# A change to a kernel

A Trainium2 kernel in raw Bass. Each change is traced through the code before it is run; then its result is given, and at the end why.

## The inputs

From the reference program:

~~~python
kernel_name = 'mk_adaln_attn_ffn_d1_seqx_r4_95f5b3'
~~~

The reference program's inputs, by name, type and shape:

~~~text
x: float32 [64, 64, 256]
condB_deltat: float32 [64]
itok_B_0_2: int32 [64]
L0_cond_amplitudes: float32 [64]
L0_cond_frequencies: float32 [64]
L0_attn_W_qkv: float32 [768, 256]
L0_attn_W_o: float32 [256, 256]
L0_attn_log_gamma: float32 [16]
L0_cond2_W1: float32 [256, 64]
L0_cond2_b1: float32 [64]
L0_cond2_v: float32 [64]
L0_ffn_clip_x: float32 [1]
L0_ffn_clip_down: float32 [1]
L0_ffn_w_gate: float32 [704, 256]
L0_ffn_w_up: float32 [704, 256]
L0_ffn_w_down: float32 [256, 704]
~~~

## The kernel

This version passes the check below. Parts that the changes do not touch are left out, as marked.

~~~python
from contextlib import ExitStack
import numpy as np
import concourse.bass as bass
from concourse import mybir
ALU = mybir.AluOpType
ACT = mybir.ActivationFunctionType
AX = mybir.AxisListType
F32 = mybir.dt.float32
F32R = mybir.dt.float32r
BF16 = mybir.dt.bfloat16
I32 = mybir.dt.int32
I8 = mybir.dt.int8
P = 128
B, S, D = 64, 64, 256
NH, DK = 16, 16
NA = 64
NI = 704
TOK = B * S
DC = D // P
HC = NH // DC
QR = HC // 2
HW = D // 2
PP = 4
TG = PP * P
G = TOK // TG
NPAIR = TOK // P
IC = -(-NI // P)
LAST = IC - 1
IH = NI - LAST * P
# ... lines 30 to 47 left out
def build(nc, x, x_t, row, kinds, cols, w_qkv_t, w_o_t, w_o, w1, w_gate, w_up, w_down, out):
    x_g = x.rearrange("b s d -> (b s) d").rearrange("(g p q) d -> g q p d", p=PP, q=P)
    out_u = out.rearrange("(c p) (n t) -> n p c t", p=P, t=512)
    xt_g = x_t.rearrange("(c p) (g t) -> g p c t", p=P, t=TG)
# ... lines 52 to 54 left out
    with ExitStack() as ctx:
        def sb(name, shape, dt=F32):
            return ctx.enter_context(nc.sbuf_tensor(name, shape, dt))
        def sem(name):
            return ctx.enter_context(nc.semaphore(name))
        psum = ctx.enter_context(nc.psum_tensor("psum", [P, 8 * 512], F32))
        bank = [psum[:, 512 * i:512 * i + 512] for i in range(8)]
# ... lines 62 to 66 left out
        qblk = carve(DC * 2 * TG).rearrange("p (c h t) -> p c h t", c=DC, h=2)
        vpad = carve(PP * 512).rearrange("p (n k) -> p n k", n=PP)
        dec = carve(DC * QR * 512).rearrange("p (c r n k) -> p c r n k", c=DC, r=QR, n=PP)
        x1T = carve(DC * TG).rearrange("p (c t) -> p c t", c=DC)
        kT = carve(DC * TG).rearrange("p (c t) -> p c t", c=DC)
        ksq = carve(DC * TG).rearrange("p (c k) -> p c k", c=DC)
        xres = carve(PP * D).rearrange("p (n d) -> p n d", n=PP)
        x1 = [carve(PP * D).rearrange("p (n d) -> p n d", n=PP) for _ in range(2)]
        xrot_flat = carve(DC * TG)
# ... lines 76 to 79 left out
        tanhT = carve(TG // 2)
        mask_t = carve(PP * S).rearrange("p (n l) -> p n l", n=PP)
        rot_flat = carve(2 * TG)
# ... lines 83 to 85 left out
        y_all = carve(DC * TG).rearrange("p (c t) -> p c t", c=DC)
# ... lines 87 to 93 left out
        pooledT = pooled[:, :].rearrange("p (c t) -> p c t", c=DC)
        at_raw = [0]
        def raw(rows, cols, dt=F32):
            n = rows * cols * (1 if dt == I8 else 4) // 4
            at_raw[0] += n
            return pooled[:, at_raw[0] - n:at_raw[0]].bitcast(dt).rearrange("p (r d) -> p r d", r=rows)
# ... lines 100 to 106 left out
        xq = xq_mem[:, :].rearrange("p (c t) -> p c t", c=DC)
# ... lines 108 to 115 left out
        cs_rows = sb("cs_rows", [P, 2, TG])
# ... lines 117 to 119 left out
        yT, yT_lo = sb("yT", [P, DC, TG], F32R), sb("yT_lo", [P, DC, TG], F32R)
        xT, xT_lo = sb("xT", [P, DC, TG], F32R), sb("xT_lo", [P, DC, TG], F32R)
# ... lines 122 to 129 left out
        gT = [sb(f"guT{i}", [P, DC, NI], BF16) for i in range(2)]
# ... lines 131 to 133 left out
        identb = sb("identb", [P, P], BF16)
# ... lines 135 to 142 left out
        cs = sb("cs", [P, 2, NPAIR])
        lg = sb("lg", [P, 5, NH])
        clip_s = sb("clip_s", [P, 3, 2])
        steps = sb("steps", [P, S])
        cnt = sb("cnt", [P, NPAIR])
        base_n = sb("base_n", [P, 5])
# ... lines 149 to 155 stand in the diff
        d_amax = sb("d_amax", [P, 3, DC])
        gu_x = sb("gu_x", [P, 2, IC])
        q8 = sb("q8", [P, 2, DC * 512], I8)
        silu = sb("silu", [P, 4, 512])
        early_ints = silu[:, :, :].rearrange("p u k -> p (u k)").bitcast(BF16)
        gu_ints = [early_ints[:, i * IC * D:(i + 1) * IC * D].rearrange("p (r d) -> p r d", r=IC) for i in range(2)]
# ... lines 162 to 167 stand in the diff
        k_col = sb("k_col", [P, IC])
        table = sb("table", [P, 1])
        h8 = silu[:, :, :].rearrange("p u k -> p (u k)").bitcast(I8)[:, 0:U * 512].rearrange("p (u k) -> p u k", k=512)
        h8_flat = h8.rearrange("p u k -> p (u k)")
        ld_row, ld_cols, ld_q, ld_k, ld_v, ld_o, ld_small, ld_d = (
            sem(n) for n in ("ld_row", "ld_cols", "ld_q", "ld_k", "ld_v", "ld_o", "ld_small", "ld_d"))
        x0_in, cs1_ok, csr_tr, csr_ok = sem("x0_in"), sem("cs1_ok"), sem("csr_tr"), sem("csr_ok")
        ld_gu = [sem("ld_gate"), sem("ld_up")]
        xin_in, xres_in, x1_out = sem("xin_in"), sem("xres_in"), sem("x1_out")
        pool_c, dve_c, act_c = sem("pool_chain"), sem("dve_chain"), sem("act_chain")
        consts = sem("consts")
        base_ok = sem("base_ok")
        zeros = sem("zeros")
        kinds_f = sem("kinds_f")
        mask_c, masks_on = sem("mask_chain"), sem("masks_on")
        xl_ok, yl_ok, wl_ok = sem("xl_ok"), sem("yl_ok"), sem("wl_ok")
        v_rep_ok = sem("v_rep_ok")
        w_ok, wk_ok = sem("w_ok"), sem("wk_ok")
        cs_ok, cs_tr, csT_ok, cs_out, cs_in = (sem(n) for n in ("cs_ok", "cs_tr", "csT_ok", "cs_out", "cs_in"))
        ang_ok, trig_ok, pow_ok = sem("ang_ok"), sem("trig_ok"), sem("pow_ok")
        lg_abs, lg_exp, lg_one, lg_ln, lg_ok = (sem(n) for n in ("lg_abs", "lg_exp", "lg_one", "lg_ln", "lg_ok"))
        dec_arg, dec_exp, dec_ok = sem("dec_arg"), sem("dec_exp"), sem("dec_ok")
        g_sc_ok, d_sc_ok = [sem("gate_sc_ok"), sem("up_sc_ok")], sem("d_sc_ok")
        rot_c, rot_left, rot_half, rot_done = sem("rot_chain"), sem("rot_left"), sem("rot_half"), sem("rot_done")
        xT_tr, xT_ok = sem("xT_tr"), sem("xT_ok")
        k_mm, kT_ok, q_mm, q_ok, pmask_ok = (sem(n) for n in ("k_mm", "kT_ok", "q_mm", "q_ok", "pmask_ok"))
        ksq_ok, var_mm, v_mm, v_ok = (sem(n) for n in ("ksq_ok", "var_mm", "v_mm", "v_ok"))
        attn_c, cond_c = sem("attn_chain"), sem("cond_chain")
        s_mm, dec_done, y_mm, yT_ok, o_mm, x1_done = (sem(n) for n in ("s_mm", "dec_done", "y_mm", "yT_ok", "o_mm", "x1_done"))
        x1T_tr, x1T0_ok, x1T1_ok, w1_mm, tanh_ok, sv_mm = (sem(n) for n in ("x1T_tr", "x1T0_ok", "x1T1_ok", "w1_mm", "tanh_ok", "sv_mm"))
        rs_ok, tables_ok = sem("rs_ok"), sem("tables_ok")
        ld_o_rows, w1o_mm, w1o_ok, gu_w_ok, y_act, y_dve = (sem(n) for n in ("ld_o_rows", "w1o_mm", "w1o_ok", "gu_w_ok", "y_act", "y_dve"))
        s_sub, ex_ok, p_ok, p_tr, pT_ok, pl_mm, pl_cp, pl_ok = (sem(n) for n in ("s_sub", "ex_ok", "p_ok", "p_tr", "pT_ok", "pl_mm", "pl_cp", "pl_ok"))
        gu_int, gu_tr, gu_ok, d_int, d_tr, dT_ok = (
            sem(n) for n in ("gu_int", "gu_tr", "gu_ok", "d_int", "d_tr", "dT_ok"))
        gate_w_ok, gx_ok = sem("gate_w_ok"), sem("gx_ok")
        xm_ok, xm_all, xs_ok = sem("xm_ok"), sem("xm_all"), sem("xs_ok")
        q8_ok, xq_ok, xq0_ok, g_mm, u_mm, silu_ok = (sem(n) for n in ("q8_ok", "xq_ok", "xq0_ok", "g_mm", "u_mm", "silu_ok"))
# ... lines 206 to 211 stand in the diff
        block = ctx.enter_context(nc.Block())
        SMALL = 16 * 2
        S_BANK = [4, 5, 6, 7]
        NS = DC * QR
        Y_BANK = [[bank[4], bank[5]], [bank[6], bank[7]]]
        K_BANK, Q_BANK, V_BANK = bank[0:2], bank[2:4], bank[0:2]
        scratch = bank[0].rearrange("q (i k) -> q i k", k=PP * NH)
# ... lines 219 to 225 stand in the diff
            return bank[3] if c < G - 1 else bank[2]
# ... lines 227 to 235 stand in the diff
            return Y_BANK[half][b][:, 0:D].rearrange("q (c n t) -> q c n t", c=DC, n=2)
        def y_part(y, b, half):
            return y[:, :, :].rearrange("q c (n b t) -> q b c n t", n=PP, b=2)[:, b, :, 2 * half:2 * half + 2, :]
        def gate_bank(v):
            return psum[:, 2048 * (v % 2):2048 * (v % 2) + span(v)]
        def up_bank(v):
            return psum[:, 2048 * (v % 2) + 1024:2048 * (v % 2) + 1024 + span(v)]
# ... lines 243 to 282 left out
        def _(sp):
# ... lines 284 to 287 left out
            sp.dma_start(x1[1][:, :, :], x_g[0]).then_inc(x0_in, 16)
# ... lines 289 to 301 left out
            def rows(g):
                sp.wait_ge(rot_done, g)
                sp.dma_start(xinT, xt_g[g]).then_inc(xin_in, 16)
            def cosines(g):
                for k in range(2):
                    sp.dma_start(cs_rows[:, k, :], cs_dram[k, bass.ds(TG * g, TG)].partition_broadcast(P)).then_inc(cs_in, 16)
# ... lines 308 to 317 left out
            rows(2)
            cosines(2)
            for g in range(1, G):
                residuals(g)
                if g + 2 < G:
                    rows(g + 2)
# ... lines 324 to 326 left out
            for u in range(2 * NB):
                if u == 0:
                    sp.wait_ge(x1_out, 16 * G)
                    sp.wait_ge(xq0_ok, DC)
                else:
                    sp.wait_ge(q8_ok, u)
                sp.dma_start(pooledT[:, :, 512 * u:512 * u + 512], x1_u[u]).then_inc(x1_in_ok[u], 16)
            for u in range(2 * NB - 3):
                sp.wait_ge(fin_ok, DC * u + DC)
                sp.dma_start(out_u[u], pooledT[:, :, 512 * u:512 * u + 512]).then_inc(out_ok, 16)
            def last_out(u, c):
                sp.dma_start(out_u[u][:, c:c + 1, :], pooledT[:, c:c + 1, 512 * u:512 * u + 512]).then_inc(out_ok, 16)
# ... lines 339 to 352 left out
        def _(pool):
            count = [0]
            def link(ins):
                count[0] += 1
                ins.then_inc(pool_c, 1)
                pool.wait_ge(pool_c, count[0])
# ... lines 359 to 362 left out
            link(pool.affine_select(out=ident[:, :], in_=ident[:, :], compare_op=ALU.not_equal, fill=1.0, base=0,
                                    pattern=[[-1, P]], channel_multiplier=1))
            link(pool.affine_select(out=hmask[:, :], in_=hmask[:, :], compare_op=ALU.is_ge, fill=0.0, base=0,
                                    pattern=[[-DK, HC]], channel_multiplier=1))
            link(pool.affine_select(out=hmask[:, :], in_=hmask[:, :], compare_op=ALU.is_ge, fill=0.0, base=DK - 1,
                                    pattern=[[DK, HC]], channel_multiplier=-1))
            for b in range(2):
                half = slice(S * b, S * b + S)
                link(pool.iota(steps[half, :], pattern=[[1, S]], base=0, channel_multiplier=-1,
                               allow_small_or_imprecise_dtypes=True))
            link(pool.memset(base[:, :, :], 1.0))
# ... lines 374 to 418 left out
            for b in range(2):
                half = slice(S * b, S * b + S)
                link(pool.affine_select(out=base[half, 0, :], in_=base[half, 0, :], compare_op=ALU.is_ge, fill=0.0, base=0,
                                        pattern=[[-1, S]], channel_multiplier=1))
                link(pool.affine_select(out=base[half, 1, :], in_=base[half, 1, :], compare_op=ALU.is_ge, fill=0.0, base=0,
                                        pattern=[[1, S]], channel_multiplier=-1))
                link(pool.affine_select(out=base[half, 2, :], in_=base[half, 2, :], compare_op=ALU.not_equal, fill=0.0, base=0,
# ... lines 426 to 433 left out
                    rotate(g + 2)
                allowed(g)
            def widen_rows(i, k):
                pool.wait_ge(q8_ok, i)
                pool.tensor_copy(xq[:, :, 512 * i:512 * i + 512], q8[:, k, :].rearrange("p (c t) -> p c t", c=DC)).then_inc(xq_ok, 1)
# ... lines 439 to 445 stand in the diff
                    if n == 1 and v == 0:
                        pool.wait_ge(x1_out, 16 * G)
                    if is_lent(n, v):
                        pool.wait_ge(up_ok, lent(n, v))
                        pool.tensor_tensor(hid_step(n, v), up_tile(n, v), silu_tile(n, v), ALU.mult).then_inc(hl_ok, 1)
# ... lines 451 to 458 left out
            lent_tile = pooledT[:, 1, TOK - 1536:TOK - 1024]
            pool.tensor_tensor(lent_tile, silu_3[:, 0:512], lent_tile, ALU.add).then_inc(fin_pool, 1)
        @block.scalar
        def _(act):
# ... lines 463 to 466 left out
            act.activation(wT[:, 0, :, :], raw_qkv[:, :, 0:D], ACT.Copy).then_inc(w_ok, 1)
            act.wait_ge(lg_abs, 2)
            act.activation(lg[:, 2, :], lg[:, 1, :], ACT.Exp, scale=-1.0).then_inc(lg_exp, 1)
            count = [0]
            def link(ins):
                count[0] += 1
                ins.then_inc(act_c, 1)
                act.wait_ge(act_c, count[0])
            def integers(raw, ints_8, ints, inv, signal):
                for r in range(raw.shape[1]):
                    ins = act.activation(ints_8[:, r, :], raw[:, r, :], ACT.Identity, scale=inv[:, r:r + 1])
                link(ins)
                act.activation(ints, ints_8, ACT.Copy).then_inc(signal, 1)
            def gate_weights_last():
                act.wait_ge(gu_tr, 2)
                act.activation(gT[0][:, 1, :], gu_bank(0, 1)[:, 0:NI], ACT.Copy).then_inc(gate_w_ok, 1)
            def down_weights(part):
                act.wait_ge(d_tr, 1)
                if part == 0:
                    act.activation(dT[:, 0:4, :], bank[0][:, :].bitcast(BF16), ACT.Copy).then_inc(dT_ok, 1)
                    return
                last_rows = bank[1][:, :].bitcast(BF16)
                act.activation(dT[:, 4, :], last_rows[:, 0:D], ACT.Copy).then_inc(dT_ok, 1)
                for b in range(2):
                    half = slice(IH * b, IH * b + IH)
                    act.activation(dT[half, LAST, :], last_rows[half, D:2 * D], ACT.Copy).then_inc(dT_ok, 1)
            def k_copies(g, k):
                act.wait_ge(k_mm, DC * g + k + 1)
                act.activation(ksq[:, k, :], K_BANK[k][:, :], ACT.Square).then_inc(ksq_ok, 1)
                act.activation(kT[:, k, :], K_BANK[k][:, :], ACT.Copy).then_inc(kT_ok, 1)
            def q_copies(g, c):
                act.wait_ge(q_mm, DC * g + c + 1)
                for odd in range(2):
                    act.activation(qblk[:, c, odd, :], Q_BANK[c][:, :], ACT.Identity, scale=pmask[:, odd:odd + 1]).then_inc(q_ok, 1)
            def y_copy(g, half):
                act.wait_ge(y_mm, 2 * g + half + 1)
                if g == G - 1:
                    act.activation(y_part(y_all, 0, half), y_psum(0, half), ACT.Copy).then_inc(y_act, 1)
                for b in range(2):
                    if g == G - 1 and b == 1:
                        act.wait_ge(y_dve, half + 1)
                    act.activation(y_part(yT, b, half), y_psum(b, half), ACT.Copy).then_inc(yT_ok, 1)
            def next_x(g):
                act.wait_ge(rot_done, g + 1)
                act.wait_ge(v_mm, 2 * g)
                for k in range(DC):
                    act.activation(xT[:, k, :], xrotT[:, k, :], ACT.Copy).then_inc(xT_ok, 1)
            def x1_columns(c, k):
                act.wait_ge(x1T_tr, DC * c + k + 1)
                act.wait_ge(x1_out, 16 * c)
                act.activation(x1T[:, k, :], x1T_bank(c)[k][:, :], ACT.Copy).then_inc((x1T0_ok, x1T1_ok)[k], 1)
            def weights_t(c):
                act.wait_ge(p_tr, c + 1)
                act.activation(pT[:, :, :].rearrange("p q j -> p (q j)"), pT_bank(c)[:, 0:PP * S], ACT.Copy).then_inc(pT_ok, 1)
            def hidden_tanh(c):
                act.wait_ge(w1_mm, c + 1)
                act.activation(tanhT, w1_bank(c)[:, 0:TG // 2], ACT.Tanh, bias=b1_col[:, 0:1]).then_inc(tanh_ok, 1)
            def exponents(c):
                act.wait_ge(s_sub, c + 1)
                act.activation(ex[:, :, :], sm[:, :, :], ACT.Exp).then_inc(ex_ok, 1)
# ... lines 527 to 536 stand in the diff
                if k:
                    act.wait_ge(xT_tr, k + 1)
                if k == 0:
                    act.wait_ge(lg_one, 1)
                    act.activation(lg[:, 3, :], lg[:, 2, :], ACT.Ln).then_inc(lg_ln, 1)
                    act.wait_ge(xT_tr, 1)
                act.activation(xT[:, k, :], bank[6 + k][:, :], ACT.Copy).then_inc(xT_ok, 1)
# ... lines 544 to 546 left out
            for k in range(2):
                act.activation(cs_rows[:, k, :], bank[4 + k][:, :], ACT.Copy).then_inc(csr_ok, 1)
            act.wait_ge(ld_v, 16)
            act.activation(wT[:, 2, :, :], raw_qkv[:, :, 2 * D:3 * D], ACT.Copy).then_inc(w_ok, 1)
            act.wait_ge(ld_o, 16)
            act.activation(woT[:, :, :], raw_o, ACT.Copy).then_inc(w_ok, 1)
# ... lines 553 to 555 left out
            act.activation(cs_T[:, :], bank[4][0:2 * NPAIR, 0:P], ACT.Copy).then_inc(csT_ok, 1)
# ... lines 557 to 560 left out
            for g in range(G):
# ... lines 562 to 571 left out
                if g >= 2:
                    pooled_rows(c - 1)
# ... lines 574 to 598 left out
                if g == 1:
                    act.activation(clip_s[:, 0, :], clip, ACT.Exp, scale=-1.0).then_inc(lg_exp, 1)
# ... lines 601 to 603 left out
                    act.wait_ge(g_sc_ok[0], 1)
                    integers(raw_gu[0], gu_8[0], gu_ints[0], g_inv[:, 0, :], gu_int)
            down_weights(1)
            down_weights(0)
            exponents(G - 1)
            weights_t(G - 1)
# ... lines 610 to 624 stand in the diff
            for n in range(NB):
                for v in range(V):
                    act.wait_ge(g_mm, V * n + v + 1)
                    if V * n + v >= len(silus):
                        made(act, *before(n, v, len(silus)))
                    act.activation(silu_tile(n, v), gate_bank(v), ACT.Silu, scale=gu_x[:, 0, v:v + 1]).then_inc(silu_ok, 1)
                    if is_lent(n, v):
                        act.wait_ge(u_mm, V * n + v + 1)
                        if lent(n, v) > len(ups):
                            act.wait_ge(hl_ok, lent(n, v) - len(ups))
                        act.activation(up_tile(n, v), up_bank(v), ACT.Copy).then_inc(up_ok, 1)
# ... lines 636 to 638 left out
            act.activation(h8[:, 1, :], hid[:, 1, :], ACT.Identity, scale=k_col[:, 0:1]).then_inc(h8_act, 1)
            for n in range(NB):
                for v in range(V):
# ... lines 642 to 645 left out
                    act.activation(h8_flat[:, 1024 * v:1024 * v + span(v)], hid_step(n, v), ACT.Identity,
                                   scale=k_col[:, v:v + 1]).then_inc(h8_act, 1)
            wait_squeezed(act, NB - 1, V - 2)
            act.activation(hid_q[:, U * NB - 3:U * NB - 1, 0:512], h8[:, 2 * V - 4:2 * V - 2, :], ACT.Copy).then_inc(hq_act, 1)
            act.wait_ge(dc_ok, 1)
            act.wait_ge(d_mm, 4 * (NB - 1))
            act.activation(silu_3[:, 0:512], bank[4 * ((NB - 2) % 2) + 3][:, :], ACT.Identity, scale=d_col[:, 1:2]).then_inc(scaled, 1)
        @block.tensor
        def _(pe):
            pe.wait_ge(consts, 1)
            def parts(o, n, hi, lo, w_hi, w_lo, low_ready, signal, stationary_w):
                def mm(w, x, k, start=False, stop=False):
                    return pe.matmul(o, w(k), x(k), start=start, stop=stop) if stationary_w else pe.matmul(o, x(k), w(k), start=start, stop=stop)
                for k in range(n):
                    mm(w_hi, hi, k, start=(k == 0))
                    mm(w_lo, hi, k)
                low_ready()
                for k in range(n):
                    last = mm(w_hi, lo, k, stop=(k == n - 1))
                if signal is not None:
                    last.then_inc(signal, 1)
            def scores(g, c):
# ... lines 668 to 673 left out
                for p in range(PP):
                    for b in range(2):
                        t = p * P + b * S
                        for r in range(QR):
                            if c == 1 and p == 0 and b == 0:
                                pe.wait_ge(dec_done, NS * g + r + 1)
                            rows = slice(32 * r, 32 * r + 32)
                            mm = pe.matmul(bank[S_BANK[r]][S * b:S * b + S, p * P:p * P + P], kT[rows, c, t:t + S], qblk[rows, c, :, t:t + S],
                                           start=True, stop=True)
                            if p == PP - 1 and b == 1:
                                mm.then_inc(s_mm, 1)
            def values(g, half, i, c):
# ... lines 686 to 690 left out
                for odd in range(2):
                    for b in range(2):
                        rows = slice(S * b, S * b + S)
                        for r in range(QR):
                            at_v = (c * QR + r) * 64 + odd * 32
                            last = pe.matmul(Y_BANK[half][b][32 * r:32 * r + 32, at_y:at_y + S], vpad[rows, p, at_v:at_v + 32],
                                             dec[rows, c, r, p, odd * S:odd * S + S], start=(odd == 0), stop=(odd == 1))
                if i == 1 and c == DC - 1:
                    last.then_inc(y_mm, 1)
# ... lines 700 to 704 left out
                    pe.wait_ge(q_ok, 2 * DC * (g + 1) + 2)
                tokens = slice(p * P, p * P + P)
                parts(o_bank(g, p // 2)[:, (p % 2) * D:(p % 2) * D + D], DC, lambda c: yT[:, c, tokens], lambda c: yT_lo[:, c, tokens],
                      lambda c: woT[:, c, :], lambda c: woT_lo[:, c, :], lambda: pe.wait_ge(yl_ok, 4 * g + 2 * (p // 2) + 2), o_mm if p % 2 else None, False)
            def pool_tokens(c):
                pe.wait_ge(pT_ok, c + 1)
# ... lines 711 to 723 stand in the diff
                    pe.wait_ge(q_ok, 2 * DC * (c + 1) + 2 * DC)
                else:
# ... lines 726 to 731 stand in the diff
            def weights_turn(c):
                pe.wait_ge(p_ok, c + 1)
                if c < G - 2:
                    pe.wait_ge(x1T0_ok, c + 2)
                elif c == G - 2:
                    pe.wait_ge(yl_ok, 4 * (G - 1) + 2)
                else:
                    pe.wait_ge(s_sub, G)
                for q in range(2):
                    last = pe.transpose(pT_bank(c)[:, q * P:q * P + P], pn[:, q, :], ident[:, :])
                last.then_inc(p_tr, 1)
            def hidden_layer(c):
# ... lines 744 to 746 left out
                for k in range(DC):
                    for h in range(2):
                        last = pe.matmul(w1_bank(c)[NA * h:NA * h + NA, 0:TG // 2], w1_sb[:, k, :], x1T[:, k, TG // 2 * h:TG // 2 * (h + 1)],
                                         start=(k == 0), stop=(k == DC - 1))
                last.then_inc(w1_mm, 1)
            def hidden_weights():
                pe.wait_ge(ld_o_rows, 16)
                pe.wait_ge(ld_small, SMALL)
                for e in range(DC):
                    for k in range(DC):
                        last = pe.matmul(bank[2][:, e * NA:e * NA + NA], raw_o_rows[:, k, e * P:e * P + P], w1_sb[:, k, :],
                                         start=(k == 0), stop=(k == DC - 1))
                last.then_inc(w1o_mm, 1)
            def halves(k, w, tokens_of, start=False, stop=False):
                for h in range(2):
                    last = pe.matmul(w1_bank(G - 1)[NA * h:NA * h + NA, 0:TG // 2], w, tokens_of[:, k, TG // 2 * h:TG // 2 * (h + 1)],
                                     start=start, stop=stop)
                return last
# ... lines 765 to 769 left out
            def hidden_of_y():
                pe.wait_ge(y_act, 2)
                pe.wait_ge(y_dve, 2)
                for k in range(DC):
                    last = halves(k, w1o[:, k * NA:k * NA + NA], y_all, stop=(k == DC - 1))
                last.then_inc(w1_mm, 1)
            def score_rows(c):
# ... lines 777 to 780 left out
                for q in range(2):
                    for e in range(2):
                        last = pe.matmul(sv_bank(c)[S * e:S * e + S, q * P:q * P + P], v_rep[:, q, :],
                                         tanhT[:, e * P:e * P + P], start=True, stop=True)
                last.then_inc(sv_mm, 1)
            def keep_clock(times, o, w, rows):
                for _ in range(times):
                    pe.matmul(o, w[:, :], rows, start=True, stop=True)
            def gate_up_weights(i, c):
                o = gu_bank(i, c)
                for k in range(IC):
                    n = P if k < LAST else IH
                    last = pe.transpose(o[:, k * P:k * P + n], gu_ints[i][0:n, k, c * P:c * P + P], identb[0:n, 0:n])
                last.then_inc(gu_tr, 1)
            def down_weights(first):
                for k in range(first, first + 2):
                    n = P if k < LAST else IH
                    o = bank[0 if k < 4 else 1][:, :].bitcast(BF16)
                    for c in range(DC):
                        a = (k % 4) * D + c * P
                        last = pe.transpose(o[0:n, a:a + P], d_ints[:, c, k * P:k * P + n], identb[:, :])
                        if k == LAST:
                            last = pe.transpose(o[IH:2 * IH, a:a + P], d_ints[:, c, k * P:k * P + n], identb[:, :])
                if first + 2 == IC:
                    last.then_inc(d_tr, 1)
# ... lines 806 to 820 left out
            def squares(g, k, half=None):
# ... lines 822 to 825 left out
                for p in range(PP) if half is None else range(2 * half, 2 * half + 2):
                    last = pe.matmul(scratch[:, 0, p * NH + k * HC:p * NH + k * HC + HC], ksq[:, k, p * P:p * P + P], hmask[:, :],
                                     start=True, stop=True)
                if k == DC - 1 and half != 0:
                    last.then_inc(var_mm, 1)
# ... lines 831 to 843 left out
            keep_clock(14, bank[3][:, 0:P], ident, ident[:, :])
            pe.wait_ge(cs1_ok, 1)
            for k in range(2):
                for p in range(PP):
                    last = pe.transpose(bank[4 + k][:, p * P:p * P + P], cs[:, k, PP + p:PP + p + 1].to_broadcast([P, P]), ident[:, :])
            last.then_inc(csr_tr, 1)
            keep_clock(2, bank[3][:, 0:P], ident, ident[:, :])
            for k, half in enumerate((rot_left, rot_done)):
                pe.wait_ge(half, 1)
                for p in range(PP):
                    last = pe.transpose(bank[6 + k][:, p * P:p * P + P], xrot[:, p, k * P:k * P + P], ident[:, :])
                last.then_inc(xT_tr, 1)
                keep_clock(4, bank[3][:, 0:P], ident, ident[:, :])
# ... lines 857 to 862 left out
            pe.transpose(bank[4][0:2 * NPAIR, 0:P], cs[:, :, :].rearrange("p k n -> p (k n)"), ident[:, :]).then_inc(cs_tr, 1)
# ... lines 864 to 868 left out
            for g in range(G):
# ... lines 870 to 880 left out
                if g == 0:
                    hidden_weights()
                    keep_clock(5, bank[3][:, 0:P], ident, ident[:, :])
# ... lines 884 to 898 left out
                if g + 1 < G:
# ... lines 900 to 905 left out
                    if g != 1:
                        pe.wait_ge(xT_ok, DC * (g + 1) + DC)
                        if g:
                            pe.wait_ge(pl_cp, 2 * c - 1)
                        project_whole(K_BANK, 1, 0, k_mm)
                        if g:
                            pe.wait_ge(pl_cp, 2 * c)
# ... lines 913 to 926 left out
                else:
                    for half in range(2):
                        for i in range(2):
                            for k in range(DC):
                                values(g, half, i, k)
                            if half == 0 and i == 0:
                                pe.wait_ge(d_int, 1)
                                pe.wait_ge(pl_cp, 2 * c)
# ... lines 935 to 945 left out
            pe.wait_ge(dT_ok, 4)
            pool_tokens(G - 2)
            weights_turn(G - 1)
            pe.wait_ge(gu_int, 2)
            gate_up_weights(0, 0)
# ... lines 951 to 985 stand in the diff
                        first_products()
                        continue
# ... lines 988 to 994 stand in the diff
                        if V * n + v >= 2:
                            m, w = before(n, v, 2)
                            if i == 0:
                                pe.wait_ge(silu_ok, V * m + w + 1)
                            elif is_lent(m, w):
                                pe.wait_ge(up_ok, lent(m, w))
                            else:
                                pe.wait_ge(h_ok, own(m, w))
# ... lines 1003 to 1009 stand in the diff
                        else:
                            for c in range(DC):
                                for b in range(2):
                                    mm = pe.matmul(o[IH * b:IH * b + IH, :], gT[i][:, c, LAST * P:NI],
                                                   xq[:, c, TB * n + 512 * b:TB * n + 512 * b + 512], start=(c == 0), stop=(c == DC - 1))
                        mm.then_inc(done, 1)
# ... lines 1016 to 1033 left out
            def wide_down(n, v, half, c):
                return pe.matmul(bank[4 * (n % 2) + 2 * half + c][:, :], dT[:, v, c * P:c * P + P], hid_q[:, U * n + 2 * v + half, 0:512],
                                 start=(v == 0), stop=False)
            def narrow_down(n, half, c):
                rows = slice(IH * half, IH * half + IH)
                pe.matmul(bank[4 * (n % 2) + 2 * half + c][:, :], dT[rows, LAST, c * P:c * P + P],
                          hid_q[rows, U * n + U - 1, 0:512], start=False, stop=True).then_inc(d_mm, 1)
# ... lines 1041 to 1060 left out
            keep_clock(18, bank[7], identb, gT[0][:, 0, 0:512])
# ... lines 1062 to 1065 left out
            every_row(bank[6], h_sc[:, 0:1], hm_ok, hm_all)
            keep_clock(8, bank[7], identb, gT[0][:, 0, 0:512])
# ... lines 1068 to 1071 left out
        def _(dve):
            count = [0]
            def link(ins):
                count[0] += 1
                ins.then_inc(dve_c, 1)
                dve.wait_ge(dve_c, count[0])
# ... lines 1078 to 1082 left out
            dve.tensor_reduce(pmask[:, :], hmask[:, :].rearrange("p (r o) -> p o r", o=2), AX.X, ALU.add).then_inc(pmask_ok, 1)
# ... lines 1084 to 1089 left out
            link(dve.tensor_scalar(ang[:, 0, :], dt_b[:, :], f_col, None, ALU.mult))
            link(dve.tensor_scalar(ang[:, 1, :], ang[:, 0, :], 1.0 / TWO_PI, ROUND, ALU.mult, ALU.add))
            link(dve.tensor_scalar(ang[:, 1, :], ang[:, 1, :], -ROUND, None, ALU.add))
            for part in (PI_1, PI_2, PI_3):
                link(dve.scalar_tensor_tensor(ang[:, 0, :], ang[:, 1, :], -part, ang[:, 0, :], ALU.mult, ALU.add))
            link(dve.tensor_scalar(ang[:, 2, :], ang[:, 0, :], 3.1415925, -3.1415925, ALU.min, ALU.max))
            link(dve.tensor_scalar(ang[:, 3, :], ang[:, 2, :], -1.0, None, ALU.mult))
            link(dve.tensor_tensor(ang[:, 3, :], ang[:, 3, :], ang[:, 2, :], ALU.min))
# ... lines 1098 to 1103 left out
            link(dve.tensor_reduce(mean[:, :, :], raw_heads, AX.X, ALU.add))
            link(dve.tensor_scalar(mean[:, :, :], mean[:, :, :], 1.0 / DK, None, ALU.mult))
# ... lines 1106 to 1113 left out
            left, right = x1[1][:, :, 0:HW], x1[1][:, :, HW:D]
            dve.tensor_tensor(rot[:, 0, :, :], left, cos, ALU.mult)
            dve.tensor_tensor(rot[:, 1, :, :], right, sin, ALU.mult).then_inc(dve_c, 1)
            dve.tensor_tensor(x1[0][:, :, 0:HW], left, sin, ALU.mult)
# ... lines 1118 to 1121 left out
            dve.tensor_tensor(x1[0][:, :, HW:D], right, cos, ALU.mult).then_inc(dve_c, 1)
            count[0] += 2
            dve.wait_ge(dve_c, count[0])
            dve.tensor_tensor(xrot[:, :, HW:D], x1[0][:, :, 0:HW], x1[0][:, :, HW:D], ALU.add).then_inc(rot_done, 1)
            dve.wait_ge(rot_done, 1)
            centred = x1[0][:, 0:DC, :]
            heads = centred.rearrange("p c (h d) -> p c h d", d=DK)
            link(dve.tensor_tensor(heads, raw_heads, mean[:, :, :].unsqueeze(3).to_broadcast([P, DC, NH, DK]), ALU.subtract))
# ... lines 1130 to 1132 left out
            for k in range(DC):
                dve.wait_ge(xT_ok, k + 1)
                dve.tensor_tensor(xT_lo[:, k, :], bank[6 + k][:, :], xT[:, k, :].bitcast(F32), ALU.subtract).then_inc(xl_ok, 1)
# ... lines 1136 to 1142 left out
            link(dve.tensor_scalar(lg[:, 1, :], lg_raw, 0.0, None, ALU.min))
# ... lines 1144 to 1150 left out
            def gu_weights(i, c):
                dve.wait_ge(gu_tr, (1, 2, 3, 4)[2 * i + c])
                dve.tensor_copy(gT[i][:, c, :], gu_bank(i, c)[:, 0:NI]).then_inc(gu_w_ok, 1)
            def scales(raw, amax, inv, signal):
                link(dve.tensor_reduce(amax, raw, AX.X, ALU.max, apply_absolute_value=True))
                link(dve.tensor_scalar(amax, amax, 1.0 / QMAX, None, ALU.mult))
# ... lines 1157 to 1163 left out
            def decays(g, c):
                for r in range(QR):
# ... lines 1166 to 1168 left out
                    dve.tensor_tensor(dec[:, c, r, :, :], bank[S_BANK[r]].rearrange("q (n k) -> q n k", n=PP), two_heads,
                                      ALU.mult).then_inc(dec_done, 1)
            def residual(g, h):
# ... lines 1172 to 1175 left out
                dve.tensor_tensor(x1[g % 2][:, two, :], o_bank(g, h).rearrange("q (p d) -> q p d", p=2), xres[:, two, :],
# ... lines 1177 to 1184 left out
            def kind_flags():
# ... lines 1186 to 1189 left out
                link(ins)
# ... lines 1191 to 1194 left out
                link(dve.tensor_reduce(base_n[:, :], base[:, :, :], AX.X, ALU.add))
# ... lines 1196 to 1198 left out
                link(dve.tensor_scalar(cnt[:, :], kind[:, 1, :], base_n[:, 4:5], base_n[:, 2:3], ALU.mult, ALU.add))
                link(dve.scalar_tensor_tensor(cnt[:, :], kind[:, 0, :], base_n[:, 3:4], cnt[:, :], ALU.mult, ALU.add))
            def pooling_setup():
                for h in range(2):
                    rows = slice(NA * h, NA * h + NA)
                    dve.tensor_scalar(v_rep[rows, h, :], ones[rows, 0:S], v_col[rows, 0:1], None, ALU.mult).then_inc(v_rep_ok, 1)
                dve.tensor_copy(identb[:, :], ident[:, :]).then_inc(dve_c, 1)
# ... lines 1206 to 1208 left out
            def newton(g):
# ... lines 1210 to 1220 left out
                for n in range(NEWTON):
                    step(dve.tensor_tensor(t, ve, y, ALU.mult))
                    step(dve.scalar_tensor_tensor(t, t, -0.5, y, ALU.mult, ALU.mult))
                    last = dve.scalar_tensor_tensor(y, t, 1.5, y, ALU.add, ALU.mult)
                    if n < NEWTON - 1:
                        step(last)
                last.then_inc(rs_ok, 1)
                assert done[0] == N_LINKS
            def scale_v(g, p):
                dve.wait_ge(rs_ok, g + 1)
                dve.wait_ge(v_mm, 2 * g + (p // 2 + 1 if g else 2 - p // 2))
                rows = V_BANK[p // 2][:, (p % 2) * D:(p % 2) * D + D].rearrange("q (n o d) -> q n o d", o=2, d=DK)
                slots = vpad[:, p, :].rearrange("q (n s d) -> q n s d", s=4, d=DK)[:, :, 0:4:3, :]
                norm = rs[:, p * NH:p * NH + NH].rearrange("q (n o) -> q n o", o=2).unsqueeze(3).to_broadcast([P, NH // 2, 2, DK])
                dve.tensor_tensor(slots, rows, norm, ALU.mult).then_inc(v_ok, 1)
# ... lines 1236 to 1238 left out
            def softmax_scores(c):
# ... lines 1240 to 1242 left out
                cstep(c, 2, dve.tensor_reduce(sm_c[:, 0, :], sm[:, :, :], AX.X, ALU.max))
                dve.tensor_tensor(sm[:, :, :], sm[:, :, :], sm_c[:, 0, :].unsqueeze(2).to_broadcast([P, PP, S]),
                                  ALU.subtract).then_inc(s_sub, 1)
            def softmax_weights(c):
                dve.wait_ge(ex_ok, c + 1)
                cstep(c, 3, dve.tensor_reduce(sm_c[:, 1, :], ex[:, :, :], AX.X, ALU.add))
# ... lines 1249 to 1254 left out
            def largest_rows(c):
                dve.wait_ge(pl_cp, 2 * c + 2)
                dve.tensor_reduce(p_max[:, c:c + 1], pooledT[:, :, TG * c:TG * c + TG], AX.XY, ALU.max,
                                  apply_absolute_value=True).then_inc(pl_ok, 1)
# ... lines 1259 to 1262 left out
            for g in range(G):
# ... lines 1264 to 1272 left out
                if g == 0:
# ... lines 1274 to 1276 left out
                    dve.tensor_copy(w1o, bank[2][:, 0:DC * NA]).then_inc(w1o_ok, 1)
                if g:
                    softmax_scores(c)
                if g >= 2 and g < G - 1:
                    largest_rows(c - 1)
# ... lines 1282 to 1289 left out
                elif g == 1:
                    down_scales()
                elif g == 2:
                    gu_scales(0)
                    dve.wait_ge(lg_exp, 2)
                    link(dve.tensor_scalar(clip_s[:, 1, :], clip_s[:, 0, :], 1.0, QMAX, ALU.add, ALU.mult))
                    link(dve.reciprocal(clip_s[:, 2, :], clip_s[:, 1, :]))
# ... lines 1297 to 1299 left out
                else:
                    largest_rows(c - 1)
                residual(g, 0)
                if g + 1 < G:
                    residual(g, 1)
            c = G - 1
# ... lines 1306 to 1331 stand in the diff
                dve.tensor_copy(x1T[:, k, :], x1T_bank(c)[k][:, :]).then_inc((x1T0_ok, x1T1_ok)[k], 1)
            def product(n, v):
                dve.wait_ge(silu_ok, V * n + v + 1)
                dve.wait_ge(u_mm, V * n + v + 1)
                dve.tensor_tensor(hid_step(n, v), up_bank(v), silu_tile(n, v), ALU.mult).then_inc(h_ok, 1)
            def largest(n, v):
                made(dve, n, v)
                dve.tensor_reduce(h_max[:, n, v:v + 1], hid_step(n, v), AX.X, ALU.max, apply_absolute_value=True).then_inc(hm_done, 1)
# ... lines 1340 to 1379 left out
            link(dve.tensor_tensor(h_max[:, :, :], h_max[:, :, :], gu_x[:, 1, :].unsqueeze(1).to_broadcast([P, NB, V]), ALU.mult))
            dve.tensor_reduce(h_sc[:, 0:1], h_max[:, :, :].rearrange("p n v -> p (n v)"), AX.X, ALU.max).then_inc(hm_ok, 1)
            dve.wait_ge(hm_all, 1)
            link(dve.tensor_reduce(h_sc[:, 1:2], bank[6][:, 0:P], AX.X, ALU.max))
            link(dve.tensor_tensor(h_sc[:, 3:4], h_sc[:, 1:2], clip_s[:, 2, 1:2], ALU.mult))
            link(dve.reciprocal(h_sc[:, 4:5], h_sc[:, 3:4]))
# ... lines 1386 to 1395 left out
            def finish(n, i):
                half, c = i // DC, i % DC
                tile = pooledT[:, c, 1024 * n + 512 * half:1024 * n + 512 * half + 512]
                dve.wait_ge(d_mm, 4 * n + (i if n == NB - 1 else DC * c + half) + 1)
                dve.wait_ge(x1_in_ok[2 * n + half], 16)
                dve.scalar_tensor_tensor(tile, bank[4 * (n % 2) + i][:, :], d_col[:, c:c + 1], tile, ALU.mult, ALU.add).then_inc(fin_ok, 1)
# ... lines 1402 to 1447 left out
~~~

## The check

Each version is built for the chip and then run in the instruction-level simulator with its race detector on. The run must end, and the outputs must be finite and agree with the reference within bounds. A version can fail by a data race, a semaphore race, a deadlock, NaN or inf, wrong values, a read of memory that it has not written, or a refusal by the build. The simulator fills memory that was never written with NaN and refuses most reads of bytes that still belong to an earlier tile.

## Change 1, to the kernel above

~~~diff
--- before.py
+++ after.py
@@ -149,7 +149,7 @@
         mean = sb("mean", [P, DC, NH])
         rs = sb("rs", [P, PP * NH])
         sm_c = sb("sm_c", [P, 4, PP])
-        p_max = sb("p_max", [P, G + 1])
+        p_max = sb("p_max", [P, G + 4])
         x_sc = sb("x_sc", [P, 8])
         g_inv = sb("g_inv", [P, 2, IC])
         g_sc = sb("g_sc", [P, 2, IC])
@@ -162,6 +162,7 @@
         ups = [xin[:, :, :].rearrange("p n d -> p (n d)"), cs_rows[:, :, :].rearrange("p r t -> p (r t)")]
         silu_2 = silu[:, :, :].rearrange("p (s h) k -> p s (h k)", s=2)
         silu_3 = sb("silu_3", [P, 1024])
+        half_0 = q8[:, 0, :].rearrange("p (c t) -> p c t", c=DC)
         silus = [silu_2[:, 0], silu_2[:, 1], silu_3[:, :]]
         h_max = sb("h_max", [P, NB, V])
         h_sc = sb("h_sc", [P, 8])
@@ -206,6 +207,7 @@
         up_ok, h_ok, hl_ok = sem("up_ok"), sem("h_ok"), sem("hl_ok")
         hm_done, hm_ok, hm_all, hs_ok = sem("hm_done"), sem("hm_ok"), sem("hm_all"), sem("hs_ok")
         scaled, fin_pool, hq_act = sem("scaled"), sem("fin_pool"), sem("hq_act")
+        half_ok, xq1_ok = [sem(f"half_ok{i}") for i in range(2)], sem("xq1_ok")
         h8_act, h8_dve, hq_dve, hq_pool, d_mm, dc_ok, fin_ok, out_ok = (
             sem(n) for n in ("h8_act", "h8_dve", "hq_dve", "hq_pool", "d_mm", "dc_ok", "fin_ok", "out_ok"))
         x1_in_ok = [sem(f"x1_in_ok{u}") for u in range(2 * NB)]
@@ -219,7 +221,7 @@
         def o_bank(g, h):
             return bank[1 + h if g < G - 1 else 3 + 2 * h]
         def x1T_bank(c):
-            return bank[2:4] if c < G - 1 else bank[6:8]
+            return bank[2:4] if c < G - 1 else [bank[7], bank[6]]
         def pT_bank(c):
             return bank[2] if c < G - 2 else bank[4]
         def w1_bank(c):
@@ -227,9 +229,11 @@
         def sv_bank(c):
             return bank[2] if c < G - 1 else bank[4]
         def pool_bank(c):
-            return bank[0:2] if c < G - 1 else bank[3:6:2]
+            return bank[0:2]
+        def last_pool_bank(k, b):
+            return bank[2 + 2 * k + b][:, 0:TG // 2]
         def gu_bank(i, c):
-            return bank[2 + 2 * c if i else 6 + c][:, :].bitcast(BF16)
+            return bank[c if i else 6 + c][:, :].bitcast(BF16)
         def pool_rows(y, c):
             return y[:, :, TG * c:TG * c + TG].rearrange("q k (p b j) -> q b k p j", b=2, j=S)
         def y_psum(b, half):
@@ -439,7 +443,6 @@
             for n in range(NB):
                 for v in range(V):
                     if v == 0 and n == 0:
-                        widen_rows(1, 1)
                         widen_rows(2, 0)
                     if (n, v) in POOL_ROWS:
                         widen_rows(POOL_ROWS[n, v], POOL_ROWS[n, v] % 2)
@@ -527,10 +530,16 @@
             def pooled_rows(c):
                 act.wait_ge(pl_mm, c + 1)
                 for b in range(2):
-                    if c == G - 1:
-                        act.wait_ge(pl_ok, G - 1 + b + 1)
+                    if c == G - 2:
+                        act.wait_ge(pl_ok, G - 2 + b + 1)
                     act.activation(pool_rows(pooledT, c)[:, b], pool_bank(c)[b].rearrange("q (k p j) -> q k p j", k=DC, j=S),
                                    ACT.Copy).then_inc(pl_cp, 1)
+            def last_pooled_rows():
+                for k in range(DC):
+                    for b in range(2):
+                        act.wait_ge(pl_ok, G + 2 * k + b + 1)
+                        act.activation(pool_rows(pooledT, G - 1)[:, b, k], last_pool_bank(k, b).rearrange("q (p j) -> q p j", j=S),
+                                       ACT.Copy).then_inc(pl_cp, 1)
             act.wait_ge(consts, 1)
             act.wait_ge(pmask_ok, 1)
             for k in range(DC):
@@ -610,15 +619,18 @@
             pooled_rows(G - 2)
             act.activation(table[:, :], f_col[:, :], ACT.Silu)
             gate_weights_last()
-            pooled_rows(G - 1)
+            last_pooled_rows()
             def round_rows(i, k):
                 if i == 2:
                     act.wait_ge(xq0_ok, DC)
-                elif i > 2:
-                    act.wait_ge(xq_ok, i - 2)
+                elif i == 3:
+                    act.wait_ge(xq1_ok, 1)
+                elif i > 3:
+                    act.wait_ge(xq_ok, i - 3)
                 act.activation(q8[:, k, :].rearrange("p (c t) -> p c t", c=DC), pooledT[:, :, 512 * i:512 * i + 512],
                                ACT.Identity, scale=x_sc[:, 4:5]).then_inc(q8_ok, 1)
             act.wait_ge(xs_ok, 1)
+            act.activation(half_0[:, 1, :], pooledT[:, 1, 0:512], ACT.Identity, scale=x_sc[:, 4:5]).then_inc(half_ok[1], 1)
             round_rows(1, 1)
             round_rows(2, 0)
             act.wait_ge(gx_ok, 1)
@@ -711,13 +723,15 @@
                 def mm(k, p, b):
                     rows = slice(S * b, S * b + S)
                     at_p = k * TG // 2 + p * S
-                    return pe.matmul(pool_bank(c)[b][:, at_p:at_p + S], x1[c % 2][rows, p, k * P:k * P + P],
+                    o = pool_bank(c)[b][:, at_p:at_p + S] if c < G - 1 else last_pool_bank(k, b)[:, p * S:p * S + S]
+                    return pe.matmul(o, x1[c % 2][rows, p, k * P:k * P + P],
                                      pT[rows, p // 2, (p % 2) * S:(p % 2) * S + S], start=True, stop=True)
                 for k in range(DC):
                     for p in range(PP):
                         for b in range(2):
                             last = mm(k, p, b)
-                last.then_inc(pl_mm, 1)
+                    if c == G - 1 or k == DC - 1:
+                        last.then_inc(pl_mm, 1)
             def x1_rows(c):
                 pe.wait_ge(x1_done, 2 * c + 2)
                 if c < G - 1:
@@ -726,6 +740,8 @@
                     pe.wait_ge(gu_w_ok, 1)
                     pe.wait_ge(gate_w_ok, 1)
                 for k in range(DC):
+                    if c == G - 1 and k:
+                        pe.wait_ge(xs_ok, 1)
                     for p in range(PP):
                         last = pe.transpose(x1T_bank(c)[k][:, p * P:p * P + P], x1[c % 2][:, p, k * P:k * P + P], ident[:, :])
                     last.then_inc(x1T_tr, 1)
@@ -951,35 +967,36 @@
             pe.wait_ge(x1_done, 2 * G)
             pool_tokens(G - 1)
             gate_up_weights(0, 1)
+            pe.wait_ge(pl_cp, 2 * (G - 1))
             gate_up_weights(1, 0)
             gate_up_weights(1, 1)
             def every_row(o, col, ready, done):
                 pe.wait_ge(ready, 1)
                 pe.transpose(o[:, 0:P], col.to_broadcast([P, P]), ident[:, :]).then_inc(done, 1)
-            pe.wait_ge(pl_cp, 2 * (G - 1))
-            every_row(bank[0], x_sc[:, 0:1], xm_ok, xm_all)
+            every_row(bank[6], x_sc[:, 0:1], xm_ok, xm_all)
             x1_rows(G - 1)
-            keep_clock(8, bank[1], identb, gT[0][:, 0, 0:512])
+            keep_clock(2, bank[0], identb, gT[0][:, 0, 0:512])
             def first_products():
+                def mm(i, c, half):
+                    o = gate_bank(0) if i == 0 else up_bank(0)
+                    return pe.matmul(o[:, 512 * half:512 * half + 512], gT[i][:, c, 0:P], xq[:, c, 512 * half:512 * half + 512],
+                                     start=(c == 0), stop=(c == DC - 1))
                 pe.wait_ge(gate_w_ok, 1)
                 pe.wait_ge(gu_w_ok, 2)
-                for half in range(2):
-                    if half:
-                        pe.wait_ge(xq_ok, 1)
-                    for c in range(DC):
-                        if half == 0:
-                            pe.wait_ge(xq0_ok, c + 1)
-                        for i in range(2):
-                            o = gate_bank(0) if i == 0 else up_bank(0)
-                            if i == 1 and half == 0:
-                                if c == 0:
-                                    pe.wait_ge(pl_cp, 2 * G)
-                                else:
-                                    pe.wait_ge(gu_w_ok, 3)
-                            mm = pe.matmul(o[:, 512 * half:512 * half + 512], gT[i][:, c, 0:P], xq[:, c, 512 * half:512 * half + 512],
-                                           start=(c == 0), stop=(c == DC - 1))
-                            if half and c == DC - 1:
-                                mm.then_inc((g_mm, u_mm)[i], 1)
+                pe.wait_ge(xq0_ok, 1)
+                mm(0, 0, 0)
+                pe.wait_ge(pl_cp, 2 * (G - 1) + 2)
+                mm(1, 0, 0)
+                pe.wait_ge(xq0_ok, 2)
+                mm(0, 1, 0)
+                pe.wait_ge(gu_w_ok, 3)
+                mm(1, 1, 0)
+                pe.wait_ge(xq1_ok, 1)
+                mm(0, 0, 1)
+                mm(0, 1, 1).then_inc(g_mm, 1)
+                mm(1, 0, 1)
+                mm(1, 1, 1).then_inc(u_mm, 1)
+                pe.wait_ge(pl_cp, 2 * (G - 1) + 4)
             def products(n):
                 for v in range(V):
                     if n == 0 and v == 0:
@@ -988,7 +1005,7 @@
                     for i, done in ((0, g_mm), (1, u_mm)):
                         o = gate_bank(v) if i == 0 else up_bank(v)
                         if v == 0 and i == 0:
-                            pe.wait_ge(xq_ok, 2 * n)
+                            pe.wait_ge(xq_ok, 2 * n - 1)
                         if n == 0 and v == 1 and i == 1:
                             pe.wait_ge(x1T0_ok, G)
                             pe.wait_ge(x1T1_ok, G)
@@ -1003,7 +1020,7 @@
                         if v < LAST:
                             for half in range(2):
                                 if v == 0 and i == 0 and half == 1:
-                                    pe.wait_ge(xq_ok, 2 * n + 1)
+                                    pe.wait_ge(xq_ok, 2 * n)
                                 for c in range(DC):
                                     mm = pe.matmul(o[:, 512 * half:512 * half + 512], gT[i][:, c, v * P:v * P + P],
                                                    xq[:, c, TB * n + 512 * half:TB * n + 512 * half + 512], start=(c == 0), stop=(c == DC - 1))
@@ -1306,26 +1323,34 @@
             softmax_scores(c)
             residual(c, 1)
             softmax_weights(c)
+            dve.wait_ge(pl_mm, G - 1)
+            for b in range(2):
+                dve.tensor_reduce(p_max[:, c - 1 + b:c + b], pool_bank(c - 1)[b][:, :], AX.X, ALU.max,
+                                  apply_absolute_value=True).then_inc(pl_ok, 1)
             gu_weights(0, 0)
-            largest_rows(c - 1)
-            dve.wait_ge(pl_mm, G)
-            for b in range(2):
-                dve.tensor_reduce(p_max[:, c + b:c + b + 1], pool_bank(c)[b][:, :], AX.X, ALU.max,
-                                  apply_absolute_value=True).then_inc(pl_ok, 1)
-            dve.wait_ge(pl_ok, G + 1)
-            dve.tensor_reduce(x_sc[:, 0:1], p_max[:, 0:G + 1], AX.X, ALU.max).then_inc(xm_ok, 1)
+            for k in range(DC):
+                dve.wait_ge(pl_mm, G + k)
+                for b in range(2):
+                    at_m = G + 2 * k + b
+                    dve.tensor_reduce(p_max[:, at_m:at_m + 1], last_pool_bank(k, b), AX.X, ALU.max,
+                                      apply_absolute_value=True).then_inc(pl_ok, 1)
+            dve.wait_ge(pl_ok, G + 4)
+            dve.tensor_reduce(x_sc[:, 0:1], p_max[:, 0:G + 4], AX.X, ALU.max).then_inc(xm_ok, 1)
             gu_weights(1, 0)
             dve.wait_ge(xm_all, 1)
-            link(dve.tensor_reduce(x_sc[:, 1:2], bank[0][:, 0:P], AX.X, ALU.max))
+            link(dve.tensor_reduce(x_sc[:, 1:2], bank[6][:, 0:P], AX.X, ALU.max))
             link(dve.tensor_tensor(x_sc[:, 3:4], x_sc[:, 1:2], clip_s[:, 2, 0:1], ALU.mult))
             dve.reciprocal(x_sc[:, 4:5], x_sc[:, 3:4]).then_inc(xs_ok, 1)
             dve.wait_ge(xs_ok, 1)
-            half_0 = q8[:, 0, :].rearrange("p (c t) -> p c t", c=DC)
-            for k in range(DC):
-                link(dve.tensor_scalar(half_0[:, k, :], pooledT[:, k, 0:512], x_sc[:, 4:5], None, ALU.mult))
-                dve.tensor_copy(xq[:, k, 0:512], half_0[:, k, :]).then_inc(xq0_ok, 1)
+            dve.tensor_scalar(half_0[:, 0, :], pooledT[:, 0, 0:512], x_sc[:, 4:5], None, ALU.mult).then_inc(half_ok[0], 1)
+            dve.wait_ge(half_ok[0], 1)
+            dve.tensor_copy(xq[:, 0, 0:512], half_0[:, 0, :]).then_inc(xq0_ok, 1)
             gu_weights(1, 1)
+            dve.wait_ge(half_ok[1], 1)
+            dve.tensor_copy(xq[:, 1, 0:512], half_0[:, 1, :]).then_inc(xq0_ok, 1)
             dve.tensor_scalar(gu_x[:, :, :], g_sc[:, :, :], x_sc[:, 3:4], None, ALU.mult).then_inc(gx_ok, 1)
+            dve.wait_ge(q8_ok, 1)
+            dve.tensor_copy(xq[:, :, 512:1024], q8[:, 1, :].rearrange("p (c t) -> p c t", c=DC)).then_inc(xq1_ok, 1)
             for k in range(DC):
                 dve.wait_ge(x1T_tr, DC * c + k + 1)
                 dve.wait_ge(x1_out, 16 * c)
~~~

### Trace

1. The hunks in order.
- `p_max` grows from G+1 to G+4 columns (G = 4096/512 = 8, so 9 to 12).
- `half_0` becomes a shared view of `q8[:, 0, :]`.
- New semaphores `half_ok[0..1]`, `xq1_ok`.
- `x1T_bank(G-1)` becomes [bank7, bank6].
- `pool_bank` is always banks 0, 1; new `last_pool_bank(k,b)` is bank 2+2k+b, columns 0:256; `gu_bank(1,c)` is bank c instead of 2+2c.
- Pool drops `widen_rows(1, 1)`.
- ScalarE: `pooled_rows` waits on `pl_ok` for c == G-2; new `last_pooled_rows`; `round_rows` waits shifted; new activation of half_0 row 1.
- PE: `pool_tokens` writes the new banks and signals `pl_mm` twice at the last chunk; `x1_rows(G-1)` waits `xs_ok` before k=1; the weight turns get `pl_cp >= 14`; `every_row` uses bank 6; `first_products` rewritten; `xq_ok` waits lowered by one.
- VectorE: the tail is reordered, with maxima of chunk G-2 read from PSUM.

2. `pl_ok` counts. `largest_rows(c-1)` runs for g = 2..6, and in the `else` branch for some g. Main-loop c is g-1, apparently. With `if g >= 2 and g < G - 1`, g = 2..6 gives chunks 0..4; the last `else` (g = 7) gives `largest_rows(c - 1)` = chunk 5. That is six, p_max columns 0..5. The tail, c = 7, writes `p_max[:, c - 1 + b:c + b]` = columns 6, 7, making `pl_ok` 8. Then at_m = 8+2k+b gives 8..11, reaching 12 = G+4. The wait `pl_ok, G + 4` is 12 and the reduce covers 0:12, all written.

3. ScalarE's matching waits: `pooled_rows(6)` waits `pl_ok >= 6+b+1` = 7, 8: bank b is copied after its own maximum. Last: G+2k+b+1 = 9..12, each after its own reduce. All increments come from one in-order engine. So the two readers of one bank are never concurrent. `pl_cp`: chunks 0..6 give 14; last gives 15..18. `largest_rows(5)` waits 12.

4. Is there a cycle in the tail? VectorE waits `pl_mm >= 7` before gu_weights(0,0). PE: `pe.wait_ge(dT_ok, 4)`, `pool_tokens(G - 2)` signals `pl_mm` = 7, then weights_turn(7) waits `p_ok` 8 (softmax_weights before it on VectorE) and `s_sub`. PE then waits `gu_int >= 2`, gate_up_weights(0,0), `x1_done >= 16`, pool_tokens(7) waiting `pT_ok` 8. ScalarE: exponents(7), weights_t(7) waiting `p_tr` 8, then `pooled_rows(6)`. weights_t does not need pooled_rows(6), so no loop. dT_ok comes from ScalarE's down_weights, ahead of exponents(7); `d_tr` comes from PE earlier in order.

5. Banks of the last pooled product: 2, 3, 4, 5. Who holds them? Bank 4 holds pT_bank(7); pool_tokens waits `pT_ok` 8, which is after ScalarE's copy of bank 4. Bank 3 and bank 5 hold o_bank(7,0), o_bank(7,1); read by residual(7,·); `x1_done, 2 * G` closes. Bank 2 holds w1_bank or sv_bank(c<7), and pT_bank for c<6; also x1T_bank. The last chunk's w1_bank body is left out, but tanh and scores of chunk 7 precede s_sub, which precedes p_ok, pT_ok. sv_bank(7) is bank 4; softmax reads it before s_sub, and weights_turn waits `s_sub, G`. Bank 2's users have therefore been drained, through chunk 7's tanh at the latest.

6. Do banks 6, 7 collide? gu_bank(0,c) is bank 6+c: transposes at gate_up_weights(0,0) to bank 6 and (0,1) to bank 7; unchanged. 704 bf16 = 1408 bytes fits one bank. `every_row(bank[6])` writes after `xm_ok`, incremented on VectorE after gu_weights(0,0)'s copy on the same queue; is the copy complete? The xm_ok reduce waits `pl_ok >= 12`, whose increments are later VectorE instructions; VectorE's queue is strict FIFO and an op starts after the former empties. A race detector might want a semaphore for PE's overwrite: before, x1_rows waited `gu_w_ok, 1` after bank 0's use. Now bank 6 is written by `every_row` before that wait. Does a completed increment on a later VectorE instruction imply completion of the earlier one? The FIFO with pipeline drain gives in-order completion, and passing code relies on the same inference, for example `dve_c` count of two with one increment on the second pair.

7. Bank 6 next: `link(dve.tensor_reduce(x_sc[:, 1:2], bank[6][:, 0:P]...` then x1_rows k=0 goes to bank 7 after `gate_w_ok` (ScalarE read bank 7). k=1 goes to bank 6 after `xs_ok`, later than that read. Good.

8. gu_bank(1,c) in banks 0, 1: needs pooled_rows(6) complete, `pl_cp >= 14` waited just before. Does ScalarE reach it? pooled_rows(6) precedes gate_weights_last, which waits `gu_tr` 2, already issued by PE. VectorE's maxima in banks 0, 1 precede pl_cp. No cycle. keep_clock writes bank 0 though: `keep_clock(2, bank[0], ...)` after x1_rows, while gu_bank(1,0) in bank 0 is read by VectorE's `gu_weights(1, 0)`. That read precedes `dve.wait_ge(xm_all, 1)` and xs_ok, and PE waits xs_ok in x1_rows, so the copy is done. keep_clock reads gT[0] row 0, ready by gu_w_ok 1.

9. first_products: gate_bank(0) is psum columns 0..1023, banks 0, 1; up_bank(0) banks 2, 3. mm(0,0,0) writes bank 0: gu_w_ok 2 waited. mm(1,0,0) writes bank 2: `pl_cp` 16 means banks 2, 3 copied (k=0, b=0, 1). gT[1][:,0] is ready by gu_w_ok 2; gT[1][:,1] by 3. mm(0,0,1) writes bank 1, held by gu_bank(1,1) until gu_w_ok 3: waited. Starts: each bank's pair is start at c=0, stop at c=1, nothing interleaved inside one bank. g_mm, u_mm each 1. The final `pl_cp` 18 frees banks 4, 5 for v=1.

10. v=1: gate_bank(1) banks 4, 5; up_bank(1) banks 6, 7, which wait `x1T0_ok, G` and `x1T1_ok, G`. The readers of `x1T_bank` are by VectorE after xq1 work. VectorE waits `x1T_tr` then reads x1T_bank k: banks 7, 6, matched. VectorE before that waits `q8_ok` 1, from ScalarE round_rows(1,1), after half_ok[1]; neither needs PE. No cycle.

11. q8 and xq. half_0 row 0 (VectorE) and row 1 (ScalarE) read pooledT 0:512, written by earlier pooled copies, ordered through xs_ok only if pl_cp of chunk 0 is seen: largest_rows(0) waited pl_cp 2. ScalarE wrote its own, but its read too is ordered by its `xs_ok` wait, behind that `pl_cp` wait. ScalarE's round_rows(1,1) reads chunk 1, its own writes, ordered through `xs_ok` as well: largest_rows(1) waited pl_cp 4. `x_sc` column 4 is ordered by `xs_ok`. q8[:,0] rewrite by round_rows(2,0) waits `xq0_ok` 2: both VectorE reads done. round_rows(3,1) waits `xq1_ok`; i=4 waits `xq_ok` 1 = widen of 2: correct. Pool's widen_rows(2,0) waits `q8_ok >= 2`: round 1, 2, single incrementer. Does SP's `sp.wait_ge(q8_ok, u)` refill stay valid? The half_0 activation signals half_ok, not q8_ok. For u=0 it waits `xq0_ok, DC`: the VectorE copy of half_0 row 1 follows half_ok[1], so ScalarE's read of pooledT is done. But does pooledT's refill of chunk 0 conflict with largest_rows(0)? Long past.

12. xq counts: n ≥ 1, v=0 half 0 waits 2n-1: n=1 gives 1 = unit 2; half 1 gives 2 = unit 3. Correct. n=0 v≥1 uses units 0, 1, PE saw xq0_ok 2 and xq1_ok 1. xq memory: does xq_mem alias something still live? VectorE's xq 512:1024 write replaces Pool's; Pool waited only q8_ok 1, which follows xs_ok. VectorE's is later. Its aliases are left out.

13. Is `last_pooled_rows` ordered before x_sc use? VectorE's half_0 does not need chunk 7. pooled view `[:, b, k]` is [P, PP, S] against `q (p j)` with 256 = 4×64: matches. `round_rows` of chunk 7 comes after ScalarE's wait for a `g_mm` that TensorE raises behind its own `pl_cp` 18 wait. The pe operand `last_pool_bank(k,b)[:, p*S:...]` fits. Row tiles: b=0 uses rows 0:64 and b=1 rows 64:128, in separate banks. Good.

14. The `before` helper and POOL_ROWS are unprinted; widen_rows order 2, 3, ... is presumed kept, because widening 3 onward comes by POOL_ROWS. Dropped pre-waits: gu_int's `early_ints` in silu is rewritten by ScalarE's silus after g_mm 1; gate_up_weights(1,1) precedes on PE. `ups`/x1 memory: pooled product reading x1[1] and x1_rows(7) reads complete before x1T1_ok.

15. Weighing: every bank move is matched by a count. The riskiest access is `every_row(bank[6])` over gu_bank(0,0), closed through `dve.wait_ge(pl_ok, G + 4)` and `xm_ok` on the same in-order VectorE queue. Residual risk lies in the left-out carve aliases. The forecast is that it passes.

Verdict before the run: it passes the check (chance of passing: 80 in 100).

### Result

The version passed the check.

## Why change 1 passed

A near version failed with a data race:

~~~text
PsumBankConflict: PSUM bank conflict (core 0): DVE READ(psum) and the earlier PE WRITE(psum) both use PSUM bank 6, partitions 0-31, and nothing orders them: the earlier instruction is PE instruction #2543 and engine DVE is only synchronized with PE instructions through #2541.
Prior Instruction I-3896 :  PE Matmult out=[dt.float32@psum_set+3072:[[4096, 128], [1, 512]]] in=[dt.bfloat16@guT0_set:[[1408, 128], [1, 512]], dt.bfloat16@identb_set:[[128, 128], [1, 128]]] start_tensor_calc=True stop_tensor_calc=True tile_size=(128, 128) tile_position=(0, 0) 
[cut]
~~~

From that version to this one:

~~~diff
--- before.py
+++ after.py
@@ -976,5 +976,5 @@
             every_row(bank[6], x_sc[:, 0:1], xm_ok, xm_all)
             x1_rows(G - 1)
-            keep_clock(2, bank[6], identb, gT[0][:, 0, 0:512])
+            keep_clock(2, bank[0], identb, gT[0][:, 0, 0:512])
             def first_products():
                 def mm(i, c, half):
~~~

The filler matmuls are where this could most easily have broken. `keep_clock(2, bank[0], identb, gT[0][:, 0, 0:512])` writes a whole bank right after `x1_rows(G - 1)`.

In this version bank 0 last held `gu_bank(1, 0)`. VectorE copies it out in `gu_weights(1, 0)`, before `dve.wait_ge(xm_all, 1)` and the reciprocal that raises `xs_ok`. TensorE passes `pe.wait_ge(xs_ok, 1)` ahead of the k = 1 transposes, so the copy is over. ScalarE's copy of chunk 6 is covered earlier by `pe.wait_ge(pl_cp, 2 * (G - 1))`, that is 14. `first_products` then overwrites bank 0 in TensorE order.

The near version aimed the filler at bank 6, which is `x1T_bank(G - 1)[1]`. VectorE reads it after `dve.wait_ge(x1T_tr, DC * c + k + 1)`, met by the last transpose. The message puts VectorE at #2541 and the conflicting matmul at #2543. That fits a last transpose at #2541 and two fillers after it. The reader is not named; likely it is that x1T copy.

The deciding rule is the PSUM page's: two engines may not touch one bank and quadrant at once, so accesses need a semaphore between them. The message applies it.

The trace in hindsight. The forecast was right. Step 8 decided it: it follows `gu_weights(1, 0)` to `xs_ok` and closes the filler's write to bank 0. Step 7 has bank 6's refill order right.

Step 10: "neither needs PE" is false. Both ScalarE instructions follow `act.wait_ge(xs_ok, 1)`, and `xs_ok` follows `xm_all` from TensorE's `every_row`; there is no cycle because that transpose comes before `x1_rows`.

Step 6: "an op starts after the former empties" is too strong: the VectorE page says a next op that is not held starts earlier.

Step 5 is wrong that the body of `w1_bank` is left out: it is printed, `return bank[3] if c < G - 1 else bank[2]`, so the last chunk's hidden layer is in bank 2, and the step's conclusion holds.

Steps 2, 12 and 14 lean on left-out lines (the condition of the `else` branch, the xq aliases, the helpers). The pass settles those for the simulator, not for the chip.

To carry over. When filler matmuls or bank assignments move, check which data in the target bank is still to be read, and that the TensorE side has waited on something later than that read; a reader waiting on the transpose before the filler is not protected from the filler.
